# A change to a kernel

A Trainium2 kernel in raw Bass. Each change is traced through the code before it is run; then its result is given, and at the end why.

## The inputs

From the reference program:

~~~python
kernel_name = 'mk_xattn_ffn_d1_seqx_r4_2b3bef'
~~~

The reference program's inputs, by name, type and shape:

~~~text
x: float32 [8, 512, 512]
ctx_2048: float32 [8, 1601, 512]
L0_xattn_wq: float32 [512, 512]
L0_xattn_bq: float32 [512]
L0_xattn_wkv: float32 [1024, 512]
L0_xattn_bkv: float32 [1024]
L0_xattn_wp: float32 [512, 512]
L0_xattn_bp: float32 [512]
L0_ffn_w_gate: float32 [512, 8]
L0_ffn_wi_0: float32 [8, 512, 256]
L0_ffn_wi_1: float32 [8, 512, 256]
L0_ffn_wo: float32 [8, 256, 512]
~~~

## The kernel

This version passes the check below. Parts that the changes do not touch are left out, as marked.

~~~python
import itertools
from contextlib import ExitStack, contextmanager
import concourse.bass as bass
from concourse import mybir
F32 = mybir.dt.float32
F16 = mybir.dt.float16
BF16 = mybir.dt.bfloat16
I32 = mybir.dt.int32
U32 = mybir.dt.uint32
ALU = mybir.AluOpType
ACT = mybir.ActivationFunctionType
AX = mybir.AxisListType
P = 128
B, N, C = 8, 512, 512
M = 1601
H, DH = 16, 32
E, TOPK, FF = 8, 2, 256
CC = C // P
QT = N // P
HB = P // DH
NBLK = H // HB
# ... lines 22 to 32 left out
        def sem(name):
            sems.append(held.enter_context(nc.semaphore(name)))
            return sems[-1]
# ... lines 36 to 42 left out
        self.eng, self.sem, self.n = eng, sem, 0
# ... lines 44 to 75 left out
    done(dve.tensor_tensor(tmp, rstd, rstd, ALU.mult))
    done(dve.scalar_tensor_tensor(out=tmp, in0=var, scalar=EPS, in1=tmp, op0=ALU.add, op1=ALU.mult))
    done(dve.tensor_scalar(tmp, tmp, -0.5, 1.5, ALU.mult, ALU.add))
    done(dve.tensor_tensor(rstd, rstd, tmp, ALU.mult))
ROUNDS = 4
TERMS = 3
GROUP = 2
GROUPS = -(-KT // GROUP)
SLOTS = HB * GROUPS
UNITS = B * NBLK
LAST = UNITS * SLOTS
LAG = 3
NP = 4
KEY_CUTS = [0, 512, 896, 1280, M]
RANGE_TILES = [range(KEY_CUTS[r] // P, -(-KEY_CUTS[r + 1] // P)) for r in range(4)]
STACK_CUTS = [0, KEY_CUTS[3], M]
LATE_GROUP = KEY_CUTS[3] // (GROUP * P)
JOB_ORDER = [("k", 0), ("k", 1), ("v", 0), ("k", 2), ("v", 1), ("k", 3), ("v", 2), ("v", 3)]
FIRST_ORDER = [("k", 0), ("k", 1), ("k", 2), ("v", 0), ("v", 1), ("k", 3), ("v", 2), ("v", 3)]
FIRST_JOBS = [28, 31, 34, 37, 39, 43, 45, 47]
FIRST_QUERIES = [29, 36, 38, 40]
FIRST_CONTEXT = [10, 16, 26, 40]
NRAW = 4
BANKS = 3
SUM_LOW, SUM_HIGH = 0.5, float(2 ** 20)
OUT_HIGH = 1e30
TT = B * N // P
TILES = (B * N * TOPK + E * (P - 1)) // P
assert B * N * TOPK % P == 0
def group_tiles(g):
    return range(GROUP * g, min(GROUP * g + GROUP, KT))
def rows_of(kt):
    return P if kt < KT - 1 else TAIL
def steps_of(job):
    kind, _, r = job
    width = KEY_CUTS[r + 1] - KEY_CUTS[r] if kind == "k" else P
# ... lines 112 to 118 stand in the diff
FOLLOWS = {
    "gate": dict(logits=1), "project": dict(y=1, x2=2, x2_store=8), "q_project": dict(q_u=1, q_high=4, q_low=5, q_store=8),
    "wp_turn": dict(wp_copy=1), "wp_row": dict(wp_spread=1),
}
FOLLOWS_END = {
    "gate": dict(logits=1), "project": dict(y=1, x2=2, x2_store=3), "turn": dict(turned=1, project=2),
    "xn_turn": dict(xn_copy=1, gate=2), "q_turn": dict(q_turned=1), "q_project": dict(q_u=1, q_high=2, q_low=3, q_store=5),
    "wp_turn": dict(wp_copy=1), "wp_row": dict(wp_spread=1),
}
FIRST, END = -64, LAST + 48
class Plan:
    def __init__(self):
        self.table = {}
        for b in range(B):
            main = b > 0
            at = NBLK * (b - 1) * SLOTS if main else FIRST
# ... lines 135 to 152 stand in the diff
            self.put("aggregate", b, 0, at + (88 if main else 29))
            self.put("norm", b, 0, at + (88 if main else 29))
            for m in range(QT):
                self.put("amax", b, m, at + (18 + 2 * m if main else 6 + m))
                for name, d in (OUT_SLOTS if main else OUT_SLOTS_END).items():
                    self.put(name, b, m, at + d + (28 + 12 * m if main else 11 + 3 * m))
                for name, d in (NORM_SLOTS if main else NORM_SLOTS_END).items():
# ... lines 160 to 166 stand in the diff
        self.end = {}
        for u in range(UNITS):
            new = [(kind, u, r) for kind, r in (JOB_ORDER if u else FIRST_ORDER)]
            if u == 0:
                for job in new:
                    at = FIRST + FIRST_JOBS[new.index(job)]
                    slices.setdefault(at, []).extend((job, m) for m in range(len(steps_of(job))))
                    self.end[job] = at
                continue
            at = (u - 1) * SLOTS
            load = [len(group_tiles(s % GROUPS)) for s in range(SLOTS)]
            total = sum(sum(steps_of(job)) for job in new)
            slot_end = [sum(load[:s + 1]) * total / sum(load) for s in range(SLOTS)]
            spent = 0
            for job in new:
                for m, step in enumerate(steps_of(job)):
                    spent += step
                    s = at + min(sum(e < spent - 0.5 for e in slot_end), SLOTS - 1)
                    slices.setdefault(s, []).append((job, m))
                self.end[job] = s
        for job, s in self.end.items():
            self.put(job[0] + "_ends", job[1], job[2], s + 1)
            if job[0] == "k" and job[2] >= 2:
                self.put("stack", job[1], job[2] - 2, s + 3)
        for v in range(UNITS):
            self.put("normalise", v, 0, (v + 1) * SLOTS + (16 if v % NBLK == 2 else 5))
            self.put("queries", v, 0, (v - 1) * SLOTS + 16 if v else FIRST + 35)
        for name, x in (("small", 5), ("wq_scale", 11), ("wq_ints", 19), ("wq_turn", 20), ("wq_copy", 27), ("sx_turn", 21),
                        ("sx_copy", 26), ("kv_high_k", 17), ("kv_low_k", 25), ("kv_high_v", 30), ("kv_low_v", 33),
                        ("wp_scale", 48), ("wp_ints", 50), ("wp_row", 50)):
            self.put(name, 0, 0, FIRST + x)
        for half in range(2):
            self.put("wp_turn", 0, half, FIRST + 52 + half)
        self.work, self.bank, self.turn, self.finish = {}, {}, {}, {}
        free_from, count = [FIRST] * BANKS, [0] * BANKS
        waiting, alone_until = [], FIRST
# ... lines 203 to 207 left out
        for s in range(FIRST, END):
# ... lines 209 to 218 left out
            while waiting and min(free_from) <= s and (not inside or alone_until <= s):
# ... lines 220 to 224 left out
                for name, d in (FOLLOWS if inside else FOLLOWS_END)[job[0]].items():
                    self.put(name, job[1], job[2], s + d)
        assert not waiting
    def put(self, name, b, m, s):
        assert FIRST <= s < END, (name, b, m, s)
        self.table.setdefault((name, s), []).append((b, m))
    def at(self, name, s):
        return self.table.get((name, s), [])
def attention_pass(nc, k, t):
    plan = Plan()
    with phase(nc) as (block, sem):
        scores, shifted, lows, used = (sem("a_" + x) for x in ("scores", "exp", "lows", "used"))
        projected, highs = sem("a_projected"), sem("a_highs")
        free = [sem(f"a_free{n}") for n in range(BANKS)]
        keys_in = [[sem(f"a_keys_in{h}{n}") for n in range(2)] for h in range(2)]
        queries_in = [sem(f"a_queries_in{n}") for n in range(2)]
        ctx_in = [sem(f"a_ctx_in{n}") for n in range(NRAW)]
        ctx_high, ctx_split = sem("a_ctx_high"), sem("a_ctx_split")
        out_copied, inverted, out_step, out_ready, dve_step = (
            sem("a_" + x) for x in ("out_copied", "inverted", "out_step", "out_ready", "dve_step"))
        x_in = [sem(f"a_x_in{n}") for n in range(2)]
        measured, q_measured, padded = sem("a_measured"), sem("a_q_measured"), sem("a_padded")
        rounded, o_ints, biased, x2_ready, rooted, centred, xn_high, xn_low = (
            sem("a_" + x) for x in ("rounded", "o_ints", "biased", "x2_ready", "rooted", "centred", "xn_high", "xn_low"))
        x2_out = [sem(f"a_x2_out{m}") for m in range(QT)]
        xn_out = [sem(f"a_xn_out{n}") for n in range(2)]
        q_in, q_rooted, q_centred, q_scaled, q_rounded, q_ints, q_high, q_low, sx_out, sx_in = (
            sem("a_" + x) for x in ("q_in", "q_rooted", "q_centred", "q_scaled", "q_rounded", "q_ints", "q_high",
                                    "q_low", "sx_out", "sx_in"))
        q_out = [sem(f"a_q_out{n}") for n in range(2)]
        scaled = sem("a_scaled")
        first_split = sem("a_first_split")
        first_in, first_keys = [sem(f"a_first_in{n}") for n in range(CC)], sem("a_first_keys")
        biases_in, rows_in, biases, gate_high, kv_in, kv_high, kv_low = (
            sem("a_" + x) for x in ("biases_in", "rows_in", "biases", "gate_high", "kv_in", "kv_high", "kv_low"))
        wq_in, wq_rounded, wq_ints, wq_turned, wq_copied, wp_in, wp_rounded, wp_ints, sx_cut, sx_turned, sx_made = (
# ... lines 261 to 266 stand in the diff
        w_q = [[t["p_low"][2 * n + half][:, :].bitcast(BF16).rearrange("p (t c) -> p t c", t=2) for half in range(2)]
               for n in range(2)]
        wq_ps = t["ps_s"][0][:, :].bitcast(BF16).rearrange("p (c o) -> p c o", c=CC)
        def high_of(kind, u, r):
            return 8 * u + (JOB_ORDER if u else FIRST_ORDER).index((kind, r)) + 1
        def wait_matmuls(eng, job):
            eng.wait_ge(projected, plan.finish[job])
        def wait_freed(eng, job):
            eng.wait_ge(free[plan.bank[job]], plan.turn[job] + 1)
        def freed(job):
            return free[plan.bank[job]]
        def bank(job):
            return t["ps_p"][plan.bank[job]]
        def token_rows(a, b, m):
            return a[(b * QT + m) * P:(b * QT + m + 1) * P, :]
        def wait_split(eng, count):
            if count <= CC:
                eng.wait_ge(first_split, count)
            else:
                eng.wait_ge(ctx_split, count - CC)
        def load_context(eng, b, n, landed):
            p = b * 4 * CC + n
            r, c = n // CC, n % CC
            a, e = KEY_CUTS[r], KEY_CUTS[r + 1]
            if p >= NRAW:
                wait_split(eng, p - NRAW + 1)
            eng.dma_start(t["ctx_raw"][p % NRAW][:, 0:e - a],
                          t["ctx_t"][b, c * P:(c + 1) * P, a:e]).then_inc(landed[p % NRAW], 16)
        def stack_keys(eng, u, h, heads, landed):
            wait_freed(eng, ("k", u, 2 + h))
            a, e = STACK_CUTS[h], STACK_CUTS[h + 1]
            for j in heads:
                for s in range(TERMS):
                    eng.dma_start(t["k_stack"][u % 2][s * DH:(s + 1) * DH, j, a:e],
                                  t["k_parts"][j * DH:(j + 1) * DH, s % 2, a:e]).then_inc(landed, 16)
        def wait_keys(eng, u, h):
            by_pool = TERMS * HB // 2 if u % 2 == 0 and h == 0 else 0
            eng.wait_ge(keys_in[h][u % 2], 16 * (TERMS * HB * (u // 2 + 1) - by_pool))
            if u == 0 and h == 0:
                eng.wait_ge(first_keys, 16 * by_pool)
        def context_low(eng, b, n):
            r, c = n // CC, n % CC
            a, e = KEY_CUTS[r], KEY_CUTS[r + 1]
            p = b * 4 * CC + n
            eng.wait_ge(ctx_high, p + 1)
            eng.tensor_tensor(t["ctx"][:, 1, c, a:e], t["ctx_raw"][p % NRAW][:, 0:e - a], t["ctx"][:, 0, c, a:e],
                              ALU.subtract).then_inc(ctx_split if p >= CC else first_split, 1)
        @block.sync
        def _(sp):
            def load_queries(v):
                sp.wait_ge(q_out[v % 2], 32 * (v // 2 + 1))
                if v >= 2:
                    sp.wait_ge(scores, SLOTS * (v - 1))
                b, kb = v // NBLK, v % NBLK
                for s in range(TERMS):
                    sp.dma_start(t["q_stack"][v % 2][s * DH:(s + 1) * DH, :, :],
                                 t["q_t"][1 if s == 2 else 0, kb, :, b * N:(b + 1) * N]
                                 .rearrange("(j d) n -> d j n", d=DH)).then_inc(queries_in[v % 2], 16)
            for s in range(FIRST, END):
                for b, _ in plan.at("q_load", s):
                    if b >= 1:
                        for n in range(2):
                            sp.wait_ge(q_out[n], 32 * (NBLK // 2) * b)
                    sp.dma_start(t["xm"][:, :, :],
                                 t["x"][b * N:(b + 1) * N, :].rearrange("(t p) c -> p t c", p=P)).then_inc(q_in, 16)
                    if b == 0:
                        sp.dma_start(wq_raw[:, :, :], t["wq"].rearrange("(t p) c -> p t c", p=P)).then_inc(wq_in, 16)
# ... lines 334 to 347 stand in the diff
                    sp.wait_ge(q_scaled, 2 * b + 1)
                    with nc.allow_non_contiguous_dma(reason="one scale for each token"):
                        sp.dma_start(t["sx"][b * N:(b + 1) * N].rearrange("(t p) -> p t", p=P),
                                     t["q_scale"][:, :]).then_inc(sx_out, 16)
                for b, _ in plan.at("sx_load", s):
                    sp.wait_ge(sx_out, 16 * b)
                    wait_freed(sp, ("q_project", b - 1, NBLK - 1))
                    sp.dma_start(t["sx_row"][:, :],
                                 t["sx"][b * N:(b + 1) * N][None, :].to_broadcast([P, N])).then_inc(sx_in, 16)
                for b, kb in plan.at("q_store", s):
                    i = b * NBLK + kb
                    sp.wait_ge(q_low, i + 1)
                    sp.dma_start(t["q_t"][:, kb, :, b * N:(b + 1) * N].rearrange("s p n -> p s n"),
                                 t["q_parts"][i % 2][:, :, :]).then_inc(q_out[i % 2], 16)
                    sp.dma_start(t["q_full"][kb, :, b * N:(b + 1) * N], t["xm"][:, kb, :]).then_inc(q_out[i % 2], 16)
                for b, m in plan.at("q_flip", s):
                    i = b * QT + m
                    sp.wait_ge(q_ints, i + 1)
                    if m == 0:
                        wait_freed(sp, ("q_project", b - 1, NBLK - 1))
                    sp.dma_start_transpose(t["xq_t"][:, :, m * P:(m + 1) * P], t["xq"][:, :]).then_inc(xq_flipped, 16)
                for b, m in plan.at("flip", s):
                    i = b * QT + m
                    sp.wait_ge(o_ints, i + 1)
                    if i >= 1:
                        wait_freed(sp, ("project", (i - 1) // QT, (i - 1) % QT))
                    sp.dma_start_transpose(t["oq_t"][:, :, :], t["oq"][:, :]).then_inc(o_flipped, 16)
                for b, m in plan.at("xn_flip", s):
                    i = b * QT + m
                    sp.wait_ge(xn_low, i + 1)
                    if i >= 2:
                        wait_freed(sp, ("gate", (i - 2) // QT, (i - 2) % QT))
                    sp.dma_start_transpose(t["xn_t"][i % 2][:, :, :, :].rearrange("p s c n -> p (s c) n"),
                                           t["xn_parts"][i % 2][:, :, :].rearrange("p s c -> p (s c)")).then_inc(xn_flipped[i % 2], 16)
                for b, m in plan.at("load", s):
                    i = b * QT + m
# ... lines 384 to 391 left out
                for b, m in plan.at("xn_store", s):
# ... lines 393 to 396 left out
            for n in range(2):
                sp.wait_ge(xn_out[n], 16 * B * QT // 2)
        @block.tensor
        def _(pe):
            def do_scores(s):
                v, j, g = s // SLOTS, s % SLOTS // GROUPS, s % GROUPS
                if s >= 2:
                    pe.wait_ge(shifted, s - 1)
                if s % SLOTS == 0:
                    wait_keys(pe, v, 0)
                    pe.wait_ge(queries_in[v % 2], 16 * TERMS * (v // 2 + 1))
                if s % SLOTS == LATE_GROUP:
# ... lines 409 to 418 left out
            def project_keys(job, m):
# ... lines 420 to 422 left out
                c0, a, e = u % NBLK * P, KEY_CUTS[r], KEY_CUTS[r + 1]
                if m == 0:
# ... lines 425 to 427 left out
                    wait_split(pe, CC * (4 * (u // NBLK) + r + 1))
# ... lines 429 to 432 left out
            def project_values(job, m):
# ... lines 434 to 436 left out
                c0 = C + u % NBLK * P
# ... lines 438 to 457 left out
            def project_outputs(job):
                _, b, m = job
                begin(job)
                if b + 1 < B:
# ... lines 462 to 468 left out
            def turn_normed(job):
# ... lines 470 to 474 left out
                for part in range(2):
                    for c in range(CC):
                        at = (part * CC + c) * P
                        mm = pe.transpose(ps[:, at:at + P], t["xn_parts"][i % 2][:, part, c * P:(c + 1) * P],
                                          k["id16"][:, :])
                mm.then_inc(projected, 1)
            def project_gate(job):
                _, b, m = job
                begin(job)
                if b + 1 < B:
# ... lines 485 to 487 left out
                for part in range(2):
                    for c in range(CC):
                        mm = pe.matmul(bank(job)[:, 0:2 * E], t["xn_t"][(b * QT + m) % 2][:, part, c, :], t["gate"][:, c, :],
                                       start=(part == 0 and c == 0), stop=(part == 1 and c == CC - 1))
# ... lines 492 to 500 left out
            def project_queries(job):
                _, b, kb = job
                begin(job)
                if b == 0 and kb == 0:
# ... lines 505 to 509 left out
                for c in range(CC):
                    mm = pe.matmul(bank(job)[:, :], t["wq_t"][:, c, kb * P:(kb + 1) * P], t["xq_t"][:, c, :],
                                   start=(c == 0), stop=(c == CC - 1))
                mm.then_inc(projected, 1)
            def do_values(s):
                v, j, g = s // SLOTS, s % SLOTS // GROUPS, s % GROUPS
# ... lines 516 to 520 left out
                for n, kt in enumerate(group_tiles(g)):
# ... lines 522 to 525 left out
                    for low, part in enumerate((p_high, t["p_low"][s % NP])):
                        for q in range(QT):
                            mm = pe.matmul(t["ps_o"][:, q * VC:(q + 1) * VC],
                                           part[0:r, n * N + q * P:n * N + (q + 1) * P], val,
                                           start=(g == 0 and n == 0 and low == 0 and q == 0),
                                           stop=(kt == KT - 1 and low == 1), skip_group_check=True)
# ... lines 532 to 550 left out
            for s in range(FIRST, END):
# ... lines 552 to 566 left out
                for job, m in plan.work.get(s, []):
# ... lines 568 to 577 left out
                    elif job[0] == "gate":
# ... lines 579 to 590 left out
        def _(act):
# ... lines 592 to 601 left out
                               ACT.Exp, scale=float(DH) ** -0.5 / WSCALE).then_inc(shifted, 1)
            def keys_high(u, r):
                a, e = KEY_CUTS[r], KEY_CUTS[r + 1]
                wait_matmuls(act, ("k", u, r))
                if u == 0 and r == 0:
                    act.wait_ge(biases, 1)
                if u >= 1 and r == 0:
                    wait_keys(act, u - 1, 0)
                if u >= 1 and r == 3:
                    wait_keys(act, u - 1, 1)
                act.activation(t["k_parts"][:, 0, a:e], bank(("k", u, r))[:, 0:e - a], ACT.Identity,
                               bias=t["bk"][:, u % NBLK:u % NBLK + 1]).then_inc(highs, 1)
            def values_high(u, r):
                tiles = RANGE_TILES[r]
                wait_matmuls(act, ("v", u, r))
                if u >= 2 and r == 0:
                    act.wait_ge(used, SLOTS * (u - 1))
                act.copy(t["v"][u % 2][:, tiles[0]:tiles[-1] + 1, :, :].rearrange("p t h c -> p (t h) c")[:, :, 0:DH],
                         bank(("v", u, r))[:, 0:len(tiles) * P].rearrange("p (t d) -> p t d", d=DH)).then_inc(highs, 1)
            def copy_out(head):
                v, j = head // HB, head % HB
                act.wait_ge(used, GROUPS * (head + 1))
                if j == 0 and v >= 2:
                    act.wait_ge(out_ready, v - 1)
                act.copy(t["o_sums"][v % 2][:, j, :, :],
                         t["ps_o"][:, 0:QT * VC].rearrange("p (q c) -> p q c", q=QT)).then_inc(out_copied, 1)
            def context_high(b, n):
                p = b * 4 * CC + n
                r, c = n // CC, n % CC
                a, e = KEY_CUTS[r], KEY_CUTS[r + 1]
                if p < CC:
                    act.wait_ge(first_in[p], 16)
                else:
                    act.wait_ge(ctx_in[p % NRAW], 16 * (p // NRAW))
                if b >= 1 and c == 0:
                    wait_matmuls(act, ("v", NBLK * b - 1, r))
# ... lines 638 to 644 stand in the diff
                act.wait_ge(rounded, 1)
                for half in range(2):
                    act.activation(w_q[n][half][:, :, :], raw[:, 2 * half:2 * half + 2, :], ACT.Identity,
                                   bias=t["unround"][:, 0:1]).then_inc(ints, 1)
            with nc.allow_non_contiguous_dma(reason="one bias for each partition"):
                act.dma_start(t["bk"][:, :], t["bkv"][0:C].rearrange("(k p) -> p k", p=P)).then_inc(biases_in, 16)
                act.dma_start(t["bq"][:, :], t["bq_in"].rearrange("(k p) -> p k", p=P)).then_inc(biases_in, 16)
            act.dma_start(t["gate_raw"][:, :, :], t["w_gate"].rearrange("(c p) e -> p c e", p=P)).then_inc(rows_in, 16)
            act.dma_start(t["bv_row"][:, :], t["bkv"][C:2 * C][None, :].to_broadcast([P, C])).then_inc(rows_in, 16)
            act.dma_start(t["bp_row"][:, :], t["bp"][None, :].to_broadcast([P, C])).then_inc(rows_in, 16)
            for s in range(FIRST, END):
                for _ in plan.at("kv_high_k", s):
                    split_high(0)
                for _ in plan.at("kv_high_v", s):
                    split_high(1)
                for _ in plan.at("wq_ints", s):
                    weight_ints(0, wq_raw, wq_rounded, wq_ints)
                for _ in plan.at("wp_ints", s):
                    weight_ints(1, wp_raw, wp_rounded, wp_ints)
                if s > LAG and (s - LAG) % GROUPS == 0 and s <= LAST + LAG:
                    copy_out((s - LAG) // GROUPS - 1)
                if 0 <= s < LAST:
                    exponentials(s)
                for u, r in plan.at("k_ends", s):
                    keys_high(u, r)
                for u, r in plan.at("v_ends", s):
                    values_high(u, r)
                for b, n in plan.at("context", s):
                    context_high(b, n)
                for b, m in plan.at("q_centre", s):
                    act.wait_ge(q_rooted, b + 1)
                    act.activation(t["xm"][:, m, :], t["xm"][:, m, :], ACT.Identity,
                                   bias=t["q_nmean"][:, m:m + 1]).then_inc(q_centred, 1)
                for b, m in plan.at("q_round", s):
                    act.wait_ge(q_scaled, 2 * b + 2)
# ... lines 680 to 695 left out
                for b, kb in plan.at("q_high", s):
                    i = b * NBLK + kb
                    wait_freed(act, ("q_project", b, kb))
                    if i >= 2:
                        act.wait_ge(q_out[i % 2], 32 * (i // 2))
                    act.activation(t["q_parts"][i % 2][:, 0, :], t["xm"][:, kb, :], ACT.Identity,
                                   bias=t["bq"][:, kb:kb + 1]).then_inc(q_high, 1)
# ... lines 703 to 706 left out
                for b, m in plan.at("ints", s):
                    i = b * QT + m
                    act.wait_ge(rounded, i + 1)
                    if i > QT * (B - 1):
                        wait_matmuls(act, ("turn", B - 1, m - 1))
# ... lines 712 to 723 left out
                for b, m in plan.at("centre", s):
# ... lines 725 to 728 left out
                for b, m in plan.at("high", s):
                    i = b * QT + m
                    act.wait_ge(centred, i + 1)
                    if i >= 2:
                        act.wait_ge(xn_out[i % 2], 16 * (i // 2))
                        if i - 2 < QT * (B - 1):
                            act.wait_ge(xn_flipped[i % 2], 16 * (i // 2))
                        else:
                            wait_matmuls(act, ("xn_turn", B - 1, m - 2))
                    act.activation(t["xn_parts"][i % 2][:, 0, :], t["o_full"][b % 2][:, m, :], ACT.Identity,
                                   scale=t["rstd"][:, m:m + 1]).then_inc(xn_high, 1)
                for b, m in plan.at("xn_copy", s):
# ... lines 741 to 743 left out
                    if i >= 2:
                        wait_matmuls(act, ("gate", (i - 2) // QT, (i - 2) % QT))
# ... lines 746 to 748 left out
        def _(dve):
            done = Steps(dve, dve_step)
            def low_probabilities(s):
# ... lines 752 to 756 left out
                high = full.bitcast(BF16).rearrange("p (n two) -> p n two", two=2)[:, :, 1]
                dve.tensor_tensor(t["p_low"][s % NP][0:r, 0:n], full, high, ALU.subtract).then_inc(lows, 1)
            def keys_low(u, r):
# ... lines 760 to 762 left out
                dve.scalar_tensor_tensor(out=t["k_parts"][:, 1, a:e], in0=bank(job)[:, 0:e - a],
                                         scalar=t["bk"][:, u % NBLK:u % NBLK + 1], in1=t["k_parts"][:, 0, a:e],
# ... lines 765 to 802 left out
            def split_low(part):
                for c in range(CC):
                    a, e = part * C, (part + 1) * C
                    dve.wait_ge(kv_high, part * CC + c + 1)
# ... lines 807 to 810 left out
            for s in range(FIRST, END):
                for _ in plan.at("small", s):
# ... lines 813 to 816 left out
                    dve.tensor_scalar(t["gate"][:, :, 0:E], t["gate_raw"][:, :, :], WSCALE, None,
                                      ALU.mult).then_inc(gate_high, 1)
                    dve.wait_ge(gate_high, 1)
                    dve.scalar_tensor_tensor(out=t["gate"][:, :, E:2 * E], in0=t["gate_raw"][:, :, :], scalar=WSCALE,
                                             in1=t["gate"][:, :, 0:E], op0=ALU.mult, op1=ALU.subtract)
# ... lines 822 to 851 left out
                if s > LAG + 2 and (s - LAG - 2) % SLOTS == 0 and s <= LAST + LAG + 2:
                    invert((s - LAG - 2) // SLOTS - 1)
# ... lines 854 to 868 left out
                for b, m in plan.at("q_amax", s):
                    dve.wait_ge(q_centred, b * QT + m + 1)
                    done(dve.tensor_reduce(t["q_amax"][:, m:m + 1], t["xm"][:, m, :], AX.X, ALU.max,
                                           apply_absolute_value=True))
                for b, _ in plan.at("q_scales", s):
# ... lines 874 to 877 left out
                    done(dve.tensor_tensor(t["tmp"][:, :], t["q_amax"][:, :], t["q_rstd"][:, :], ALU.mult))
# ... lines 879 to 891 left out
                for b, kb in plan.at("q_u", s):
                    job = ("q_project", b, kb)
# ... lines 894 to 896 left out
                    dve.scalar_tensor_tensor(out=t["xm"][:, kb, :], in0=bank(job)[:, :], scalar=t["sq"][:, kb:kb + 1],
                                             in1=t["sx_row"][:, :], op0=ALU.mult, op1=ALU.mult).then_inc(freed(job), 1)
                for b, kb in plan.at("q_low", s):
                    i = b * NBLK + kb
                    dve.wait_ge(q_high, i + 1)
                    dve.scalar_tensor_tensor(out=t["q_parts"][i % 2][:, 1, :], in0=t["xm"][:, kb, :],
                                             scalar=t["bq"][:, kb:kb + 1], in1=t["q_parts"][i % 2][:, 0, :],
                                             op0=ALU.add, op1=ALU.subtract).then_inc(q_low, 1)
                for b, m in plan.at("amax", s):
                    dve.wait_ge(out_ready, NBLK * (b + 1))
# ... lines 907 to 931 left out
                for b, m in plan.at("low", s):
# ... lines 933 to 936 left out
                                             scalar=t["rstd"][:, m:m + 1], in1=t["xn_parts"][i % 2][:, 0, :],
                                             op0=ALU.mult, op1=ALU.subtract).then_inc(xn_low, 1)
                for b, m in plan.at("logits", s):
                    job = ("gate", b, m)
                    wait_matmuls(dve, job)
                    dve.tensor_reduce(t["logits"][:, b * QT + m, :],
                                      bank(job)[:, 0:2 * E].rearrange("p (two e) -> p e two", two=2), AX.X,
                                      ALU.add).then_inc(freed(job), 1)
        @block.gpsimd
        def _(pool):
            out_done = Steps(pool, out_step)
            def normalise(v):
                b, kb = v // NBLK, v % NBLK
                sums, out = t["o_sums"][v % 2], t["o_full"][b % 2][:, :, kb * P:(kb + 1) * P]
                heads = out.rearrange("p q (j d) -> p j q d", d=DH)
                pool.wait_ge(out_copied, HB * (v + 1))
                if kb == 0 and b >= 2:
                    pool.wait_ge(xn_low, QT * (b - 1))
                out_done(pool.tensor_tensor(heads, sums[:, :, :, 0:DH], sums[:, :, :, DH:2 * DH], ALU.add))
                pool.wait_ge(inverted, v + 1)
                out_done(pool.tensor_tensor(heads, heads, t["o_inv"][:, v, :, :, None].to_broadcast([P, HB, QT, DH]),
                                            ALU.mult))
                pool.tensor_tensor(out, out, t["bv_row"][:, None, kb * P:(kb + 1) * P].to_broadcast([P, QT, P]),
                                   ALU.add).then_inc(out_ready, 1)
            def inverse_std(v, rstd):
                r = t["rstd_tmp"][:, :]
                for n in range(3):
                    out_done(pool.tensor_tensor(r, rstd, rstd, ALU.mult))
                    out_done(pool.tensor_tensor(r, r, v, ALU.mult))
                    out_done(pool.tensor_scalar(r, r, -0.5, 1.5, ALU.mult, ALU.add))
                    last = pool.tensor_tensor(rstd, rstd, r, ALU.mult)
                    if n < 2:
                        out_done(last)
                return last
            for s in range(FIRST, END):
# ... lines 972 to 985 stand in the diff
                        pool.wait_ge(q_centred, b * QT)
                        pool.wait_ge(q_scaled, 2 * b)
                    out_done(pool.tensor_scalar(t["q_nmean"][:, :], t["q_mv"][:, :, 0], -1.0, None, ALU.mult))
                    inverse_std(t["q_var"][:, :], t["q_rstd"][:, :]).then_inc(q_rooted, 1)
                for b, _ in plan.at("norm", s):
                    mv = t["moments"][:, b * QT:(b + 1) * QT, :]
                    pool.wait_ge(measured, b + 1)
                    if b >= 1:
                        pool.wait_ge(xn_low, b * QT)
                    out_done(pool.tensor_scalar(t["nmean"][:, :], mv[:, :, 0], -1.0, None, ALU.mult))
                    inverse_std(t["var"][:, :], t["rstd"][:, :]).then_inc(rooted, 1)
                for v, _ in plan.at("normalise", s):
                    normalise(v)
                for b, m in plan.at("bias", s):
                    i = b * QT + m
                    pool.wait_ge(x_in[i % 2], 16 * (i // 2 + 1))
                    pool.tensor_tensor(t["x_in"][i % 2][:, :], t["x_in"][i % 2][:, :], t["bp_row"][:, :],
                                       ALU.add).then_inc(biased, 1)
                for b, m in plan.at("x2", s):
                    i = b * QT + m
                    wait_freed(pool, ("project", b, m))
                    pool.wait_ge(biased, i + 1)
                    pool.tensor_tensor(t["o_full"][b % 2][:, m, :], t["o_full"][b % 2][:, m, :], t["x_in"][i % 2][:, :],
                                       ALU.add).then_inc(x2_ready, 1)
def attention(nc, k, t):
    with ExitStack() as held:
        sb = lambda name, shape, dt=F32: sbuf(nc, held, "a_" + name, shape, dt)
        t = dict(t)
        t["ctx"] = sb("ctx", [P, 2, CC, KT * P], F16)
        t["ctx_raw"] = [sb(f"ctx_raw{n}", [P, 512]) for n in range(NRAW)]
        t["v"] = [sb(f"v{n}", [P, KT, HB, VC], F16) for n in range(2)]
        t["k_stack"] = [sb(f"k_stack{n}", [TERMS * DH, HB, M], F16) for n in range(2)]
        t["k_parts"] = sb("k_parts", [P, 2, M], F16)
        t["p"] = [sb(f"p{n}", [P, GROUP * N]) for n in range(NP)]
        t["p_low"] = [sb(f"p_low{n}", [P, GROUP * N], F16) for n in range(NP)]
# ... lines 1021 to 1034 left out
        for name in ("q_nmean", "q_rstd", "q_amax", "q_scale", "q_mul", "tmp", "o_amax", "so", "o_mul", "nmean", "rstd",
# ... lines 1036 to 1068 left out
def attention_with_maximum(nc, k, t):
    ROUNDS = [range(0, 8), range(8, KT)]
    with ExitStack() as held:
# ... lines 1072 to 1087 left out
        with nc.Fori(0, B) as b, nc.Fori(0, NBLK) as kb, phase(nc) as (block, sem):
# ... lines 1089 to 1096 left out
            def _(sp):
                sp.dma_start(ctx[:, :, :], t["ctx_t"][bass.ds(b, 1), :, :].rearrange("a (c p) n -> p (a c) n", p=P)).then_inc(loaded, 16)
                for n in range(2):
                    sp.dma_start(w[:, n, :, :], t["wkv_t"][:, bass.ds(kb * P + n * C, P)].rearrange("(c p) f -> p c f", p=P)).then_inc(loaded, 16)
                with nc.allow_non_contiguous_dma(reason="one bias for each partition"):
                    sp.dma_start(bk[:, :], t["bkv"][bass.ds(kb * P, P)].rearrange("(p a) -> p a", a=1)).then_inc(loaded, 16)
                sp.dma_start(bv[:, :], t["bkv"][bass.ds(kb * P + C, P)][None, :].to_broadcast([P, P])).then_inc(loaded, 16)
                with nc.allow_non_contiguous_dma(reason="one bias for each partition"):
                    sp.dma_start(bq[:, :], t["bq_in"][bass.ds(kb * P, P)].rearrange("(p a) -> p a", a=1)).then_inc(loaded, 16)
                sp.dma_start(q_t[:, :], t["q_full"][bass.ds(kb, 1), :, bass.ds(b * N, N)].rearrange("a p n -> (a p) n")).then_inc(loaded, 16)
                sp.wait_ge(biased, 1)
                sp.dma_start(t["o"][bass.ds(b * N, N), bass.ds(kb * P, P)].rearrange("(t p) c -> p t c", p=P), out[:, :, :]).then_inc(stored, 16)
# ... lines 1109 to 1198 left out
def project_outputs(nc, k, t):
    with ExitStack() as held:
# ... lines 1201 to 1215 left out
        with nc.Fori(0, B // ROUNDS) as i, phase(nc) as (block, sem):
            (step, quantized, turned, copied, projected, biased, scaled, x2_ready, measured, rooted, shifted,
             normed, high, split, xn_turned, xn_copied, gated, logits_in) = (
                sem("u_" + n) for n in
                ("step", "quantized", "turned", "copied", "projected", "biased", "scaled", "x2_ready", "measured",
                 "rooted", "shifted", "normed", "high", "split", "xn_turned", "xn_copied", "gated", "logits_in"))
# ... lines 1222 to 1246 left out
            def _(pool):
# ... lines 1248 to 1252 left out
                for n in range(ROUNDS):
# ... lines 1254 to 1263 left out
                    pool.wait_ge(high, n + 1)
# ... lines 1265 to 1267 left out
            def _(act):
# ... lines 1269 to 1274 left out
                for n in range(ROUNDS):
# ... lines 1276 to 1289 left out
                    act.copy(parts[n % 2][:, :, 0, :], xn[:, :, :]).then_inc(high, 1)
# ... lines 1291 to 1344 left out
            def _(pe):
# ... lines 1346 to 1365 left out
                for n in range(ROUNDS):
                    if n + 1 < ROUNDS:
                        project(n + 1)
                    for g in range(4):
                        if g == 0:
                            pe.wait_ge(high, n + 1)
# ... lines 1372 to 1384 left out
                    for m in range(QT):
                        for part in range(2):
                            for c in range(CC):
                                last = pe.matmul(ps_g[:, m * 2 * E:(m + 1) * 2 * E],
                                                 parts_t[:, part, c, m * P:(m + 1) * P], t["gate"][:, c, :],
                                                 start=(part == 0 and c == 0), stop=(part == 1 and c == CC - 1))
# ... lines 1391 to 1395 left out
def route(nc, k, t):
    with ExitStack() as held, phase(nc) as (block, sem):
        raw = [sbuf(nc, held, f"e_raw{n}", [P, 2, 2 * FF], F32) for n in range(PIECES)]
        loaded = [sem(f"e_loaded{n}") for n in range(PIECES)]
        high, split = sem("e_high"), sem("e_split")
        def weight_piece(e, n, part):
            return t["wi"][:, e, part, 2 * n:2 * n + 2, :] if n < 2 else t["wo"][:, e, part, :, :]
# ... lines 1403 to 1438 left out
        before = sb("before", [P, P])
# ... lines 1440 to 1470 left out
        def _(act):
            def high_pieces(experts):
                for e in experts:
                    for n in range(PIECES):
                        act.wait_ge(loaded[n], 32 * (e + 1))
                        act.mul(weight_piece(e, n, 0), raw[n][:, :, :], WSCALE).then_inc(high, 1)
# ... lines 1477 to 1501 left out
        def _(dve):
            done = Steps(dve, step)
            pieces = iter([(e, n) for e in range(E) for n in range(PIECES)])
            def low_pieces(count):
                flat = lambda a: a.rearrange("p a b -> p (a b)")
                for e, n in itertools.islice(pieces, count):
                    dve.wait_ge(high, PIECES * e + n + 1)
# ... lines 1509 to 1638 left out
def run_experts(nc, k, t):
    with ExitStack() as held, phase(nc) as (block, sem):
# ... lines 1641 to 1643 left out
        gate = [sb(f"gate{n}", [P, FF], F32) for n in range(2)]
        inner = [sb(f"inner{n}", [P, FF], F32) for n in range(2)]
        parts = [sb(f"parts{n}", [P, 2, FF], F16) for n in range(2)]
        it = [sb(f"it{n}", [P, 2, MB, P], F16) for n in range(2)]
# ... lines 1648 to 1659 left out
        x_turned, x_copied, hidden, gated, multiplied, high, split, i_turned, i_copied, produced, y_ready = (
            sem("f_" + n) for n in ("x_turned", "x_copied", "hidden", "gated", "multiplied", "high", "split",
                                    "i_turned", "i_copied", "produced", "y_ready"))
        @block.gpsimd
        def _(pool):
# ... lines 1665 to 1680 left out
            def scatter(n):
                pool.wait_ge(added, n + 1)
                pool.indirect_dma_start(
                    out=t["out"][:, :], out_offset=bass.IndirectOffsetOnAxis(ap=t["targets"][:, n:n + 1], axis=0),
                    in_=z[n % NZ][:, :], in_offset=None,
                    bounds_check=B * N - 1, oob_is_err=False).then_inc(z_out[n % NZ], 16)
# ... lines 1687 to 1703 left out
        def _(pe):
# ... lines 1705 to 1724 left out
            def turn_inner(n):
# ... lines 1726 to 1728 left out
                for part in range(2):
                    for m in range(MB):
                        at = (part * MB + m) * P
                        last = pe.transpose(ps_i[n % 2][:, at:at + P], parts[n % 2][:, part, m * P:(m + 1) * P],
# ... lines 1733 to 1758 left out
        def _(act):
# ... lines 1760 to 1766 left out
            for n in range(TILES):
                act.wait_ge(hidden, n + 1)
                act.activation(gate[n % 2][:, :], ps_h[n % 2][:, 0:FF], ACT.Silu, scale=1.0 / WSCALE).then_inc(gated, 1)
                act.wait_ge(multiplied, n + 1)
                act.copy(parts[n % 2][:, 0, :], inner[n % 2][:, :]).then_inc(high, 1)
# ... lines 1772 to 1776 left out
        def _(dve):
# ... lines 1778 to 1803 left out
            for n in range(TILES + ADDED):
# ... lines 1805 to 1808 left out
                if n < TILES:
                    dve.wait_ge(gated, n + 1)
                    dve.scalar_tensor_tensor(out=inner[n % 2][:, :], in0=ps_h[n % 2][:, FF:2 * FF],
                                             scalar=1.0 / WSCALE, in1=gate[n % 2][:, :], op0=ALU.mult,
                                             op1=ALU.mult).then_inc(multiplied, 1)
                    dve.wait_ge(high, n + 1)
# ... lines 1815 to 1820 left out
def program(nc, x, ctx_t, wq, bq, wkv_t, bkv, wp, bp, w_gate, wi_0, wi_1, w_out, out):
    x = x.rearrange("b n c -> (b n) c")
    out = out.rearrange("b n c -> (b n) c")
    t = {"x": x, "out": out, "ctx_t": ctx_t, "wkv_t": wkv_t, "bkv": bkv, "bq_in": bq, "wi_0": wi_0, "wi_1": wi_1,
         "w_out": w_out, "wq": wq, "wp": wp, "bp": bp, "w_gate": w_gate}
    for name, shape, dt in (
        ("q_full", (NBLK, P, B * N), F32),
        ("q_t", (2, NBLK, P, B * N), F16),
        ("sx", (B * N,), F32),
        ("o", (B * N, C), F32),
        ("xr", (B * N, 2 * C), F32),
# ... lines 1832 to 1835 left out
    with ExitStack() as held:
# ... lines 1837 to 1840 left out
        t["gate"], t["logits"] = sb("gate", [P, CC, 2 * E], F16), sb("logits", [P, TT, E])
        t["weights"] = sb("weights", [P, TOPK, TT])
        t["expert_of"] = sb("expert_of", [1, TILES], I32)
        with ExitStack() as outputs:
# ... lines 1845 to 1848 left out
            with ExitStack() as early:
                t["wkv"] = sbuf(nc, early, "wkv", [P, 2, CC, 2 * C], F16)
                t["wq_t"] = sbuf(nc, early, "wq_t", [P, CC, C], BF16)
                t["bk"], t["bv_row"] = sbuf(nc, early, "bk", [P, NBLK], F32), sbuf(nc, early, "bv_row", [P, C], F32)
                t["sq"], t["bq"] = (sbuf(nc, early, n, [P, NBLK], F32) for n in ("sq", "bq"))
# ... lines 1854 to 1865 left out
def kernel(**inputs):
# ... lines 1867 to 1880 left out
    args.append(nc.dram_tensor("out_0_dram", (B, N, C), F32, kind="ExternalOutput").ap())
# ... lines 1882 to 1884 left out
~~~

## The check

Each version is built for the chip and then run in the instruction-level simulator with its race detector on. The run must end, and the outputs must be finite and agree with the reference within bounds. A version can fail by a data race, a semaphore race, a deadlock, NaN or inf, wrong values, a read of memory that it has not written, or a refusal by the build. The simulator fills memory that was never written with NaN and refuses most reads of bytes that still belong to an earlier tile. The race detector takes semaphore waits and drains, with what follows from them, as order. Queue order serves between TensorE's matmuls and transposes, except in the row-tile case below; on another engine it does not order a compute instruction's write after an earlier compute instruction's read, whatever the distance. It also counts as data races, when nothing orders them, two engines on one PSUM bank and 32-partition quadrant, reads included; two matmuls from different row tiles of one tiling mode into one bank and quadrant; and two Pool instructions in which different Q7 cores both read or both write the same 16 partitions, the cores being counted from each operand's start partition. A wait on an engine's compute instruction covers its earlier compute instructions. Most reads of SBUF or PSUM bytes last written under another tensor's name are refused, padding included.

## Change 1, to the kernel above

~~~diff
--- before.py
+++ after.py
@@ -112,7 +112,7 @@
     return [width] * (TERMS * CC * (1 if kind == "k" else len(RANGE_TILES[r])))
 OUT_SLOTS = dict(load=-6, bias=-2, round=0, ints=3, flip=4, project=10, stats=24)
 OUT_SLOTS_END = dict(load=0, bias=4, round=0, ints=1, turn=2, stats=8)
-NORM_SLOTS = dict(centre=0, high=1, low=2, xn_flip=4, xn_store=6, gate=12)
+NORM_SLOTS = dict(centre=0, high=1, low=2, xn_flip=4, xn_store=6, gate=16)
 NORM_SLOTS_END = dict(centre=0, high=1, low=2, xn_turn=3, xn_store=3)
 QUANT_SLOTS = dict(q_round=0, q_ints=3, q_flip=4)
 QUANT_SLOTS_FIRST = dict(q_round=0, q_ints=1, q_turn=2)
@@ -135,18 +135,18 @@
             self.put("q_load", b, 0, at)
             self.put("q_aggregate", b, 0, at + (14 if main else 9))
             self.put("q_norm", b, 0, at + (15 if main else 9))
-            self.put("q_scales", b, 0, at + (34 if main else 20))
+            self.put("q_scales", b, 0, at + (31 if main else 20))
             if main:
                 self.put("sx_store", b, 0, at + 36)
                 self.put("sx_load", b, 0, at + 58)
             for m in range(QT):
                 self.put("q_stats", b, m, at + (6 + 2 * m if main else 6))
-                self.put("q_centre", b, m, at + (24 + 2 * m if main else 13))
-                self.put("q_amax", b, m, at + (27 + 2 * m if main else 18))
+                self.put("q_centre", b, m, at + (21 + 2 * m if main else 13))
+                self.put("q_amax", b, m, at + (24 + 2 * m if main else 18))
                 for name, d in (QUANT_SLOTS if main else QUANT_SLOTS_FIRST).items():
                     self.put(name, b, m, at + d + (36 + 12 * m if main else 21 + m))
             for kb in range(NBLK):
-                self.put("q_project", b, kb, at + (82 + 6 * kb if main else FIRST_QUERIES[kb]))
+                self.put("q_project", b, kb, at + (85 + 6 * kb if main else FIRST_QUERIES[kb]))
             at = NBLK * (b + 1) * SLOTS
             main = b + 1 < B
             self.put("scales", b, 0, at + (26 if main else 10))
@@ -160,7 +160,7 @@
                     self.put(name, b, m, at + d + (100 + 8 * m if main else 30 + 3 * m))
             for r in range(4):
                 for c in range(CC):
-                    at = (NBLK * b - 2) * SLOTS + (12, 19, 25, 31)[r] + (0, 2, 3, 5)[c] if b else FIRST + FIRST_CONTEXT[r]
+                    at = (NBLK * b - 2) * SLOTS + 13 + 7 * r + (0, 2, 3, 5)[c] if b else FIRST + FIRST_CONTEXT[r]
                     self.put("context", b, CC * r + c, at)
                     self.put("context_load", b, CC * r + c, at - 6 if b else FIRST + (0, 4, 12, 42)[r])
         slices = {}
@@ -261,6 +261,7 @@
             sem("a_" + x) for x in ("wq_in", "wq_rounded", "wq_ints", "wq_turned", "wq_copied", "wp_in", "wp_rounded",
                                     "wp_ints", "sx_cut", "sx_turned", "sx_made"))
         o_flipped, xn_flipped, xq_flipped = sem("a_o_flipped"), [sem(f"a_xn_flipped{n}") for n in range(2)], sem("a_xq_flipped")
+        kv_in_v = sem("a_kv_in_v")
         kv_raw = t["p"]
         wq_raw, wp_raw = t["o_full"]
         sx_diag, wp_diag = (t["x_in"][n][:, :].rearrange("p (t n) -> p t n", t=QT) for n in range(2))
@@ -334,14 +335,12 @@
                         for part in range(2):
                             for c in range(CC):
                                 sp.dma_start(kv_raw[c][:, part * C:(part + 1) * C],
-                                             t["wkv_t"][c * P:(c + 1) * P, part * C:(part + 1) * C]).then_inc(kv_in, 16)
+                                             t["wkv_t"][c * P:(c + 1) * P, part * C:(part + 1) * C]).then_inc((kv_in, kv_in_v)[part], 16)
                 for u, h in plan.at("stack", s):
                     stack_keys(sp, u, h, range(HB) if u or h else range(HB // 2), keys_in[h][u % 2])
                 for v, _ in plan.at("queries", s):
                     load_queries(v)
                 for b, n in plan.at("context_load", s):
-                    if b or n >= CC:
-                        load_context(sp, b, n, ctx_in)
                     if b == 0 and n == 2 * CC - 1:
                         sp.dma_start(wp_raw[:, :, :], t["wp"].rearrange("(t p) c -> p t c", p=P)).then_inc(wp_in, 16)
                 for b, _ in plan.at("sx_store", s):
@@ -638,7 +637,7 @@
                 act.copy(t["ctx"][:, 0, c, a:e], t["ctx_raw"][p % NRAW][:, 0:e - a]).then_inc(ctx_high, 1)
             def split_high(part):
                 for c in range(CC):
-                    act.wait_ge(kv_in, 16 * (part * CC + c + 1))
+                    act.wait_ge((kv_in, kv_in_v)[part], 16 * CC)
                     act.mul(t["wkv"][:, 0, c, part * C:(part + 1) * C], kv_raw[c][:, part * C:(part + 1) * C],
                             WSCALE).then_inc(kv_high, 1)
             def weight_ints(n, raw, rounded, ints):
@@ -972,14 +971,17 @@
                 if s == 0:
                     pool.wait_ge(rows_in, 48)
                 for b, n in plan.at("context_load", s):
-                    if b == 0 and n < CC:
-                        load_context(pool, b, n, first_in)
+                    if b == 0 and n < 2 * CC:
+                        load_context(pool, b, n, first_in if n < CC else ctx_in)
                 for u, h in plan.at("stack", s):
                     if u == 0 and h == 0:
                         stack_keys(pool, u, h, range(HB // 2, HB), first_keys)
                 for b, n in plan.at("context", s):
                     if b >= 1 or n >= CC:
                         context_low(pool, b, n)
+                        ahead = b * 4 * CC + n + NRAW
+                        if ahead < B * 4 * CC:
+                            load_context(pool, ahead // (4 * CC), ahead % (4 * CC), ctx_in)
                 for b, _ in plan.at("q_norm", s):
                     pool.wait_ge(q_measured, b + 1)
                     if b >= 1:
~~~

### Trace

1. Hunks in order.
- `NORM_SLOTS` gate 12→16: slots of the `gate` jobs.
- `q_scales` 34→31, `q_centre` 24→21, `q_amax` 27→24; `q_project` 82→85.
- `context` offsets 12,19,25,31 → 13,20,27,34.
- New semaphore `kv_in_v`; the second half of the wkv loads increments it.
- SP no longer calls `load_context`; it keeps the `wp_raw` load.
- `split_high` waits for `16 * CC` on the semaphore of its part.
- Pool loads p = 0..7 at `context_load`, and p + 4 after each `context_low`. Buffers `ctx_raw[p % 4]`, semaphores `ctx_in`, `first_split`, `ctx_split`.

2. Constants. 1601 keys give 13 tiles, so GROUPS = 7, SLOTS = 28, UNITS = 32, LAST = 896, END = 944. One batch spans 112 slots.

3. Is each context piece still loaded exactly once? Pool takes p = 0..3 with `first_in` and p = 4..7 with `ctx_in`, through `n < 2 * CC`. `context_low` on Pool runs for p = 4..127 and loads p + 4, that is 8..127, because `ahead < 128` stops the last four. Piece 60 loads 64, which becomes b = 4, n = 0. Each piece is loaded once.

4. Do the counts agree? Act waits `ctx_in[p % NRAW]` for `16 * (p // NRAW)`. For p = 4 this is 16, the first increment; for p = 8 it is 32; for p = 127 it is 496, the 31st increment. A load p + 4 is issued only after `context_low(p)` waited `ctx_high >= p + 1`, so Act's wait for p has already been met. Two loads never share a semaphore in flight.

5. Can a load overwrite raw bytes still being read? For p = 8, `wait_split` gets count 5, hence `ctx_split >= 1`, which the subtraction for p = 4 increments on completion. That subtraction itself waited for Act's copy. The Trainium skill's DMA page makes a completion wait the order needed before a dependent DMA, and Pool waits on its own compute semaphore here. For p = 4..7 the counts 1..4 use `first_split`, after the low parts of p = 0..3. Both readers are covered.

6. Does Pool block itself at the start? At FIRST+4 it waits for `first_split`. Pieces 0..3 were issued at FIRST+0; Act copies at FIRST+10, and the subtractions for n < CC are not Pool's, by `if b >= 1 or n >= CC`. The lines that run them are left out, apparently on DVE. The next printed Pool work is `q_norm` at FIRST+9, whose `q_rooted` is first used by `q_centre` at FIRST+13. Nothing printed at or before FIRST+10 on Act needs the blocked Pool. This closes on the printed lines.

7. Later in batch 0, contexts are at FIRST+16, 26 and 40. Pool at +16 issues 8..11, used at +26; at +26 it issues 12..15, used at +40; at +40 it issues batch 1's first four pieces. Producers always precede in slots.

8. Main batches, slots relative to `(NBLK*b-2)*SLOTS`. Job widths: k = 6144, 4608, 4608, 3852; v = 6144, 4608, 4608, 4608; total 39180. Weighted by group load, the ends are about k0 4, k1 7, v0 11, k2 15, v1 18, k3 21, v2 24, v3 27. Act waits for v(r) of unit 4b-1 at c = 0: contexts start at 13, 20, 27, 34 against ends 11, 18, 24, 27. So the range is no longer read when it is rewritten, and the wait, not the slot, gives the order. `context_low` follows through `ctx_high`.

9. Are contexts ready for the next batch? k0..k3 of unit 4b start near 28, 32, 39, 46; the last pieces sit at 18, 25, 32, 39. PE's `wait_split(pe, CC * (4 * (u // NBLK) + r + 1))` is met by earlier slots. The loads now have about seven slots between issue and use, with no dependence on SP.

10. `kv_in` and `kv_in_v`: four DMAs each, so 64, and `16 * CC` = 64. The wait for all four covers each chunk, stricter than a partial count over DMAs in flight. `split_high(0)` at FIRST+17 and `(1)` at +30 both follow the issue at FIRST. Left-out lines could wait on `kv_in`, but the low split starts from `kv_high`. The listed semaphores of this phase total about 87 with the new one, against the 256 on the core, of which some are reserved.

11. `wp_raw` now loads without SP first waiting for the splits. It writes `o_full[1]`; `wq_raw` is `o_full[0]`, a different buffer, and unit outputs arrive much later. No conflict printed.

12. Query slots relative to 112(b-1): stats 6..12, aggregate 14, `q_norm` 15, `q_centre` 21..27, `q_amax` 24..30, `q_scales` 31, `sx_store` and first `q_round` 36. Each m's maximum comes three slots after its centring, and semaphore `q_centred` guards it. The order survives. Lines inside `q_scales` are left out, but its inputs are complete at 30.

13. `q_project` is requested at 85, 91, 97, 103, after the last `q_flip` at 76. Stores follow at +8: 93, 99, 105, 111. Does SP deadlock? `load_queries(4b)` is at 100 and of the stores needs only the one at 93. `q_load` of the next batch is at 112 and waits for `32 * (NBLK // 2) * b`, including the store at 111. In an SP slot `q_load` stands before `q_store`, so any one-slot delay of the last projection (store at 112) would hang SP for ever. The former margin was 3 slots; now it is zero.

14. Is projection kb = 3 delayed? It starts when a bank is free; the reservation lines are left out. Slot 103 is 19 in its unit. k3 started at 18 and v1 ended at 18, holding two banks. k2 ended at 15 and is evacuated about 16, so its bank should be free near 17 or 18. The preceding side projection sits at 97 (slot 13) and leaves its bank by about 15, its `q_u` being one slot later. Project jobs are at 38..74 and gates at 4..28 modulo 112, so no side job competes. Delay zero is likely, though `alone_until` cannot be checked from the printed lines.

15. Gates now fall four slots later. `xn_flip` m at 104+8m needs gate m-2, requested at 100+8m with logits at 101+8m: still before. The last main gates are at 900, 908, 916, 924; batch 7's first `xn_turn` is at 929 and its last gate about 940, logits 941, below END = 944. Some bank contention with turn jobs from 909 exists, but three banks and a stats offset of 8 leave slack.

16. Weighing: the riskiest new memory access is Pool's load over `ctx_raw`, closed by `wait_split(eng, p - NRAW + 1)`. The only serious remaining risk is a hang if bank allocation moves the last `q_project` past slot 103. The visible occupancy favours no delay, so the forecast is a pass.

Verdict before the run: it passes the check (chance of passing: 72 in 100).

### Result

The version passed the check.

## Why change 1 passed

A near version failed with a semaphore race:

~~~text
SemaphoreRace: Activation (I-26563) waits for semaphore $170 a_kv_in >= 16, which can be met by SP (I-91) (incremented it to 16) and also by SP (I-98) (incremented it to 128): on hardware the wait may pass after either.
~~~

From that version to this one:

~~~diff
--- before.py
+++ after.py
@@ -262,4 +262,5 @@
                                     "wp_ints", "sx_cut", "sx_turned", "sx_made"))
         o_flipped, xn_flipped, xq_flipped = sem("a_o_flipped"), [sem(f"a_xn_flipped{n}") for n in range(2)], sem("a_xq_flipped")
+        kv_in_v = sem("a_kv_in_v")
         kv_raw = t["p"]
         wq_raw, wp_raw = t["o_full"]
@@ -335,5 +336,5 @@
                             for c in range(CC):
                                 sp.dma_start(kv_raw[c][:, part * C:(part + 1) * C],
-                                             t["wkv_t"][c * P:(c + 1) * P, part * C:(part + 1) * C]).then_inc(kv_in, 16)
+                                             t["wkv_t"][c * P:(c + 1) * P, part * C:(part + 1) * C]).then_inc((kv_in, kv_in_v)[part], 16)
                 for u, h in plan.at("stack", s):
                     stack_keys(sp, u, h, range(HB) if u or h else range(HB // 2), keys_in[h][u % 2])
@@ -637,5 +638,5 @@
             def split_high(part):
                 for c in range(CC):
-                    act.wait_ge(kv_in, 16 * (part * CC + c + 1))
+                    act.wait_ge((kv_in, kv_in_v)[part], 16 * CC)
                     act.mul(t["wkv"][:, 0, c, part * C:(part + 1) * C], kv_raw[c][:, part * C:(part + 1) * C],
                             WSCALE).then_inc(kv_high, 1)
~~~

The place that breaks most easily is the wkv load. SP issues eight DMAs in slot `FIRST`, two parts of four chunks, with no wait between them. The near version counted all eight on `kv_in` and let Act wait for `16 * (part * CC + c + 1)`. Its first wait, 16, is the one in the message: I-91 takes the semaphore to 16 and I-98 to 128, so different increments can meet it.

The deciding rule is in the message. The Trainium skill's DMA page supports it: each DMA adds its 16 in pieces from engines that finish independently, so a partial count over several DMAs in flight does not identify a landed chunk.

Here part 0 increments `kv_in` and part 1 `kv_in_v`, four DMAs each. `act.wait_ge((kv_in, kv_in_v)[part], 16 * CC)` asks for 64, the whole total, so all four must have landed.

The old increments and waits also stand in the passing kernel before the change. The near version differs from that kernel in the moved context loads and slots. SP's removed `load_context` calls come after the eight issues.

The moved loads hold through `wait_split(eng, p - NRAW + 1)` and Act's `ctx_in` wait.

On a chip. No chip run of this version is shown, and a pass in the simulator leaves that open.

The trace in hindsight. The forecast was right. Step 10 decides it: 4 DMAs × 16 = 64 = `16 * CC` on each semaphore, "stricter than a partial count over DMAs in flight". The last step nevertheless ranked `ctx_raw` as the riskiest access; the near run shows that the shared count was what failed. The recounts agree: job total 39180, 87 listed semaphores, query stores at 93 to 111, last logits at 941.

Step 6 rested on left-out lines for the first low splits, step 14 on the left-out bank reservation, and step 15 partly on assumed slack among three banks. The pass settles, for the simulator, that Pool's wait at FIRST+4 does not block the start and that the zero margin of step 13 causes no hang.

To carry over. When DMAs issued together share a semaphore, and earlier waits do not already order the waiting engine after enough of them to meet its wait, check that each wait asks for the full total of the DMAs counted there, or that every increment it does not count is ordered after the wait or after the increments it counts, and recheck such old waits when a change moves other loads off the issuing queue. Splitting the semaphore by group and waiting for each group's total is sound.
